# A change to a kernel

A Trainium2 kernel in raw Bass. Each change is traced through the code before it is run; then its result is given, and at the end why.

## The inputs

From the reference program:

~~~python
kernel_name = 'mk_adj_resnorm_d4_adj_r2_5c4e47'
~~~

The reference program's inputs, by name, type and shape:

~~~text
x: float32 [32, 256, 384]
adj: float32 [32, 256, 256]
L0_gnn_Wq: float32 [384, 384]
L0_gnn_bq: float32 [384]
L0_gnn_Wk: float32 [384, 384]
L0_gnn_bk: float32 [384]
L0_gnn_Wv: float32 [384, 384]
L0_gnn_bv: float32 [384]
L0_gnn_beta: float32 []
L1_gnn_Wq: float32 [384, 384]
L1_gnn_Wk: float32 [384, 384]
L1_gnn_Wv: float32 [384, 384]
L1_gnn_bv: float32 [384]
L1_gnn_Wo: float32 [384, 384]
L1_gnn_bo: float32 [384]
L2_gnn_Wl: float32 [2, 384, 384]
L2_gnn_bl: float32 [2, 384]
L2_gnn_Ws: float32 [2, 384, 384]
L2_gnn_bs: float32 [2, 384]
L2_gnn_Wr: float32 [2, 384, 384]
L2_gnn_br: float32 [2, 384]
L2_gnn_ln_w: float32 [2, 384]
L2_gnn_ln_b: float32 [2, 384]
L3_gnn_Wq: float32 [384, 384]
L3_gnn_Wk: float32 [384, 384]
L3_gnn_Wv: float32 [384, 384]
L3_gnn_bv: float32 [384]
L3_gnn_Wo: float32 [384, 384]
L3_gnn_bo: float32 [384]
~~~

## The kernel

This version passes the check below. Parts that the changes do not touch are left out, as marked.

~~~python
from contextlib import ExitStack
import concourse.bass as bass
from concourse import mybir
P = 128
B, N, D, H = 32, 256, 384, 12
HD = D // H
GP = 2
PAIRS = B // GP
QT = N // P
T = GP * QT
TOK = GP * N
KC = D // P
J = P // HD
NH = GP * H
GROUPS = H // J
NPT = 8
NPB = 3
NSH = 3
STAGES = 4
SUBS = 2
UNITS = GP * SUBS
MASKED = 9.0e15
FMAX = 3.4e38
LN_EPS, L2_LN_EPS, L2_SUM_EPS = 1e-5, 1e-12, 1e-10
RSQRT_MAGIC = float(0x5F3759DF)
NEWTON = 3
ALU = mybir.AluOpType
ACT = mybir.ActivationFunctionType
F32 = mybir.dt.float32
F32R = mybir.dt.float32r
I32 = mybir.dt.int32
AX = mybir.AxisListType
ESTIMATE = 3
BEGUN = 2 * QT + ESTIMATE
LAG_T, LAG_PV = 2, 4
NAT, ONT = 4, 9
OUT, SUM, ESTIMATED, APPLY = 0, 1, 4, 7
KEEP_RES, KEEP_EDGE = 4, 2
FOLDS = 4
FOLDED = N // 4
PROJ_AT = {0: (0, 1), 1: (2,), 2: (3, 4), 3: (5,), 4: (6,), 5: (7,), 6: (8,), 8: (9,), 10: (10,)}
PROJ_USES = 3 * KC + QT
K_USE, Q_USE, V_USE = KC, 2 * KC, 3 * KC
HEADS_USE = {False: (3, 4, 5), True: (5, 8, 11)}
END_USE = {False: (6, 7), True: (12, 13, 15, 16, 18, 19)}
ATT_USES = {False: 5, True: 9}
class Sem:
    def __init__(self, handle, credit):
        self.h, self.credit, self.base, self.per = handle, credit, credit, 0
    def at(self, unit, k):
        i, per_iteration, n = unit
        return i * (per_iteration * self.per) + (self.base + n * self.per + k)
def graph(i, n):
    return (i, GP, n)
def of_parity(i, n):
    return (i, 1, n // GP)
def stage_unit(i, u):
    return (i, UNITS, u)
def wait_apart(eng, s, value):
    eng.wait_ge(s.h, value)
    eng.nop(nofuse=True)
class Norm:
    def __init__(self, sb, name):
        self.stats, self.mv = sb(name + "stats", [P, QT, 6]), sb(name + "mv", [P, QT, 2])
        self.var, self.half = sb(name + "var", [P, QT]), sb(name + "half", [P, QT], I32)
        self.rstd = sb(name + "rstd", [P, QT])
# ... lines 67 to 94 left out
        self.xT = sb(n + "xT", [P, 2, KC, N], F32R)
        self.unit_xT = (self.xT, None if self.attn else sb(n + "xT_odd", [P, 2, KC, N], F32R))
# ... lines 97 to 122 left out
            self.hp = sb(n + "hp", [P, 3, T, D])
            self.rows = sb(n + "rows", [P, SUBS, 5, D])
# ... lines 125 to 133 left out
        def row(name):
            return w[name].rearrange("(a d) -> a d", a=1).broadcast_to([P, D])
# ... lines 136 to 141 left out
            for s in range(SUBS):
                for m, name in enumerate(("bl", "bs", "br", "ln_w", "ln_b")):
                    yield self.rows[:, s, m, :], w[n + name][s:s + 1, :].broadcast_to([P, D])
        else:
            yield self.v_bias[:], row(n + "bv")
            yield self.o_bias[:], row(n + "bo")
PRODUCTS = ((0, 0), (0, 1), (0, 2), (1, 0), (1, 2), (1, 1))
EDGES_AT = 4
def halves(eng, half):
    half(-1, 1, False, False, True)
    half(0, 0, False, True, True)
    half(0, 1, True, True, True)
    with eng.Fori(1, PAIRS - 1) as i:
        half(i, 0, True, True, True)
        half(i, 1, True, True, True)
    half(PAIRS - 1, 0, True, True, True)
    half(PAIRS - 1, 1, True, True, False)
    half(PAIRS, 0, True, False, False)
    half(PAIRS, 1, False, False, False)
def units(eng, unit):
    def pair(i, before, last):
        order = [(0, 1), (1, 0), (0, 2), (1, 1)]
        hurried = 1 if isinstance(i, int) and i == 0 else None
        if isinstance(i, int) and i == PAIRS - 1:
            order.remove((0, 2))
            order += [None]
            hurried = 2
        following = [*order[1:], (0, GP + 1) if hurried != 2 else None]
        for u, (this, nxt) in enumerate(zip(order, following), 1):
            unit(i, u, this, nxt, before, last, u == hurried, u - 1 == hurried)
            before, last = this, before
    unit(0, 0, (0, 0), (0, 1), None, None, False, False)
    pair(0, (0, 0), None)
    with eng.Fori(1, PAIRS - 1) as i:
        pair(i, (1, -1), (0, 0))
    pair(PAIRS - 1, (1, -1), (0, 0))
    unit(PAIRS, 1, None, None, None, (1, -1), False, False)
def first_unit(i, n):
    if isinstance(i, int) and GP * i + n == 0:
        return (0, UNITS, 0)
    return (i, UNITS, SUBS * n - 1)
def is_graph(i, n):
    return not isinstance(i, int) or 0 <= GP * i + n < B
def head_at(i, b, s, lag, prev, cur):
    if s >= lag:
        return (b, s - lag) if cur else None
    return (b - 1, s - lag + H) if prev else None
def head_ahead(i, b, s, cur, nxt):
    if s < H - 1:
        return (b, s + 1) if cur else None
    return (b + 1, 0) if nxt else None
def build(nc, x_in, adj_in, w, out):
    ctx = ExitStack()
    with ctx:
        def sb(name, shape, dt=F32):
            return ctx.enter_context(nc.sbuf_tensor(name, shape, dt))
        sems = []
        def sem(name, credit=0):
            sems.append(Sem(ctx.enter_context(nc.semaphore(name)), credit))
            return sems[-1]
        def bank(name):
            return ctx.enter_context(nc.psum_tensor(name, [P, 512], F32))
        proj_ps = [bank(f"proj{r}") for r in range(2)]
        att_ps = [bank(f"att{r}") for r in range(2)]
        sc_ps = [bank(f"scores{r}") for r in range(2)]
        pt_ps = [bank(f"probsT{r}") for r in range(2)]
        ident = sb("ident", [P, P])
        ahead = sb("ahead", [P, P])
        behind = sb("behind", [P, P])
# ... lines 211 to 225 left out
        x_full = sem("x_full")
        proj_hi = sem("proj_hi")
        proj_free = sem("proj_free", 2)
        proj_act = sem("proj_act", 2)
# ... lines 230 to 242 left out
        ln_step = sem("ln_step")
# ... lines 244 to 247 left out
        hp_ready = sem("hp_ready")
        xs = [x_in] + [nc.dram_tensor(f"x_after{n}", (B * N, D), F32, kind="Internal").ap()
                       for n in range(3)] + [out]
        adj_v = adj_in.rearrange("(n b) (q p) k -> b n p q k", b=GP, p=P)
        def nodes(ap):
            return ap.rearrange("(n b q p) d -> b n p q d", b=GP, q=QT, p=P)
# ... lines 254 to 257 left out
        for n, L in enumerate(layers):
            L.first = sum(len(before.mats) for before in layers[:n])
        for L in layers:
            with ExitStack() as own:
                L.alloc(lambda name, shape, dt=F32: own.enter_context(nc.sbuf_tensor(name, shape, dt)), shared)
# ... lines 263 to 294 left out
        def leave(L):
            for s in sems:
                s.base += s.per * PAIRS * (GP if L.attn else UNITS)
                s.per = 0
            for s in (*x_loaded, *adj_loaded, *stored):
                s.base -= 16 * PAIRS * ((GP if L.attn else UNITS) - 1)
            if not L.attn:
                for s in (kept, y_ready):
                    s.base -= PAIRS * (UNITS - GP)
            w_hi.base += len(L.mats)
            w_lo.base += len(L.mats)
            b_loaded.base += 16 * L.n_bias
        def heads_bank(L, n, gr):
            return att_ps[(ATT_USES[L.proj] * (n % GP) + HEADS_USE[L.proj][gr]) % 2]
        def end_bank(L, n, k):
            return att_ps[(ATT_USES[L.proj] * (n % GP) + END_USE[L.proj][k]) % 2]
        def unit_bank(u, k):
            return proj_ps[(9 * u + (*range(5), 8, 5, 6, 7)[k]) % 2]
        def begin():
            for s in sems:
                s.base, s.per = s.credit, 0
        block = ctx.enter_context(nc.Block())
        @block.sync
        def _(sp):
# ... lines 319 to 324 left out
                def load_x(i, n):
                    b = n % GP
                    sp.dma_start(L.x[:, QT * b:QT * b + QT, :], src_x[b][i + n // GP]).then_inc(x_loaded[b].h, 16)
                def load_adj(i, n):
                    b = n % GP
                    sp.dma_start(L.adj[:, QT * b:QT * b + QT, :], adj_v[b][i + n // GP]
                                 ).then_inc(adj_loaded[b].h, 16)
                def load(i, n):
                    load_x(i, n)
                    load_adj(i, n)
                def store(i, n):
                    b = n % GP
                    wait_apart(sp, y_ready, y_ready.at(graph(i, n), 1))
                    sp.dma_start(dst_x[b][i + n // GP], L.y[:, QT * b:QT * b + QT, :]).then_inc(stored[b].h, 16)
                def load_matrix(k):
                    if k >= STAGES:
                        sp.wait_ge(w_lo.h, k - STAGES + 1)
                    sp.dma_start(stage[:, k % STAGES, :, :],
                                 w[all_mats[k]].rearrange("(c p) n -> p c n", p=P)
                                 ).then_inc(w_loaded[k % STAGES].h, 16)
                def load_next(b):
                    sp.wait_ge(stored[b].h, stored[b].at(of_parity(PAIRS, b), 0))
                    sp.dma_start(L.x[:, 0:QT, :], dst_x[b][0]).then_inc(x_loaded[b].h, 16)
                    sp.dma_start(L.adj[:, 0:QT, :], adj_v[b][0]).then_inc(adj_loaded[b].h, 16)
# ... lines 349 to 364 left out
                def half(i, b, prev, cur, nxt):
                    if is_graph(i, b) and is_graph(i, b + GP):
                        wait_apart(sp, kept, kept.at(graph(i, b), 1))
                        wait_apart(sp, edge_ready, edge_ready.at(graph(i, b), 1))
                        wait_apart(sp, proj_full, proj_full.at(graph(i, b), KC))
                        load(i, b + GP)
                    if nxt:
                        g, nb = graph(i, b + 1), (b + 1) % GP
                        wait_apart(sp, proj_free, proj_free.at(g, V_USE))
                        for j in range(J):
                            for r, (first, step) in enumerate(((0, 2), (0, 3), (1, 1))):
                                sp.dma_start(L.kq_stack[HD * r:HD * r + HD, nb, j, :, :, :].bitcast(F32),
                                             L.kq_parts[HD * j:HD * j + HD, first:first + step + 1:step, :, :]
                                             .bitcast(F32)).then_inc(stacked[j].h, 16)
                    if is_graph(i, b - 2):
                        store(i, b - 2)
                        if L.n < 3 and isinstance(i, int) and (i, b) == (PAIRS, 0):
                            load_next(0)
# ... lines 383 to 414 left out
        def _(pool):
# ... lines 416 to 428 left out
            def keep_residual(L, i, n, prev=False):
                g, b = graph(i, n), n % GP
                pool.wait_ge(x_loaded[b].h, x_loaded[b].at(of_parity(i, n), 16))
                if not L.attn:
                    if prev:
                        wait_apart(pool, ln_step, ln_step.at((i, UNITS, SUBS * n - 2), L.sum_steps))
                    pool.nop(nofuse=True)
                    tiles = slice(QT * b, QT * b + QT)
                    g_.tensor_copy(L.res[:, tiles, :], L.x[:, tiles, :]).then_inc(kept.h, 1)
                    return
                if prev:
                    if L.proj:
                        pool.wait_ge(att_free.h, att_free.at(graph(i, n - 2), 3 * QT))
                    else:
                        pool.wait_ge(ln_step.h, ln_step.at(graph(i, n - 2), L.steps - ESTIMATE - 2))
                row = L.o_bias if L.proj else L.v_bias
                for t in range(QT * b, QT * b + QT):
                    ins = g_.tensor_tensor(L.res[:, t, :], L.x[:, t, :], row[:], ALU.add)
                ins.then_inc(kept.h, 1)
# ... lines 448 to 464 left out
            def newton(L, norm, g, estimated, first=0):
                pool.wait_ge(ln_step.h, ln_step.at(g, estimated))
                for step in range(first, first + 4 * NEWTON, 4):
                    g_.tensor_tensor(L.tmp[:], norm.rstd[:], norm.rstd[:], ALU.mult).then_inc(newton_step.h, 1)
                    pool.wait_ge(newton_step.h, newton_step.at(g, step + 1))
                    g_.tensor_tensor(L.tmp[:], L.tmp[:], norm.var[:], ALU.mult).then_inc(newton_step.h, 1)
                    wait_apart(pool, newton_step, newton_step.at(g, step + 2))
                    g_.tensor_scalar(L.tmp[:], L.tmp[:], -0.5, 1.5, ALU.mult, ALU.add).then_inc(newton_step.h, 1)
                    pool.wait_ge(newton_step.h, newton_step.at(g, step + 3))
                    g_.tensor_tensor(norm.rstd[:], norm.rstd[:], L.tmp[:], ALU.mult).then_inc(newton_step.h, 1)
                    pool.wait_ge(newton_step.h, newton_step.at(g, step + 4))
                pool.sem_inc(rstd_ready.h, 1)
            def half(L, i, b, prev, cur, nxt):
                for s in range(H):
                    at = head_ahead(i, b, s, cur, nxt)
                    if at and L.proj:
                        g, h = graph(i, at[0]), at[1]
                        pool.wait_ge(fold_done.h, fold_done.at(g, h))
                        pool.wait_ge(sc_read.h, sc_read.at(g, h + 1))
                        g_.tensor_tensor(L.fold[:], L.shifted[:, h % NSH, :, 0:N // 2],
                                         L.shifted[:, h % NSH, :, N // 2:N], ALU.add).then_inc(fold_half.h, 1)
                        pool.wait_ge(abs_done.h, abs_done.at(g, h // 2 + 1 - FOLDS // 2))
                        pool.wait_ge(fold_half.h, fold_half.at(g, h + 1))
                        g_.tensor_tensor(L.folded[:, h % FOLDS, :, :], L.fold[:, :, 0:FOLDED],
                                         L.fold[:, :, FOLDED:2 * FOLDED], ALU.add).then_inc(fold_done.h, 1)
                    if nxt and s == KEEP_EDGE:
                        keep_edge(L, i, b + 1, prev)
                    if cur and s == KEEP_RES:
                        keep_residual(L, i, b, is_graph(i, b - 2))
                    if is_graph(i, b - 2) and s == ESTIMATED:
                        newton(L, L.norms[0], graph(i, b - 2), L.steps)
            for L in layers:
                enter(L)
                pool.wait_ge(b_loaded.h, b_loaded.base + 16 * L.n_bias)
                if L.n == 0:
                    g_.tensor_scalar(L.neg_beta[:], L.neg_beta[:], -1.0, None, ALU.mult).then_inc(pool_step.h, 1)
                    pool.wait_ge(pool_step.h, 4)
                if L.attn:
                    halves(pool, lambda *a: half(L, *a))
                else:
                    def unit(i, u, this, nxt, before, last, early, done):
                        def biases(ns):
                            for n in ns:
                                q, m = PRODUCTS[n]
                                pool.wait_ge(proj_act.h, proj_act.at(stage_unit(i, u), n + 1))
                                hp = L.hp[:, m, QT * (u % 2) + q, :]
                                g_.tensor_tensor(hp, hp, L.rows[:, this[0], m, :], ALU.add
                                                 ).then_inc(hp_ready.h, 1)
                        gp = stage_unit(i, u - 1)
                        if last and last[0] == 1:
                            newton(L, L.norms[0], stage_unit(i, u - 2), L.steps, 4 * NEWTON)
                        if before:
                            newton(L, L.norms[1], gp, L.first_steps)
                            if before[0] == 0:
                                pool.sem_inc(rstd_ready.h, 1)
                                pool.sem_inc(newton_step.h, 4 * NEWTON)
                        if this:
                            biases(range(len(PRODUCTS)))
                            if this[0] == 0:
                                keep_residual(L, i, this[1], is_graph(i, this[1] - GP))
                    units(pool, unit)
                leave(L)
        @block.tensor
        def _(pe):
# ... lines 529 to 531 left out
            t_ = nc.tensor
            def parts3(ps, lhsT, rhs):
                terms = [(c, a, b) for c in range(KC) for a, b in ((0, 0), (0, 1), (1, 0))]
                for n, (c, a, b) in enumerate(terms):
                    mm = t_.matmul(ps, lhsT(a, c), rhs(b, c), start=n == 0, stop=n == len(terms) - 1)
                return mm
            for L in layers:
# ... lines 539 to 541 left out
                def w_part(m):
                    return lambda a, c: (L.w_hi, L.w_lo)[a][:, m, c, :]
                def transpose_chunk(ps, src, b, c):
                    for q in range(QT):
                        mm = t_.transpose(ps[:, P * q:P * q + P], src[:, QT * b + q, P * c:P * c + P], ident[:])
                    return mm
# ... lines 548 to 568 left out
                def scores(g, b, h):
                    j, c = divmod(h, KC)
                    if c == 0:
                        pe.wait_ge(stacked[j].h, stacked[j].at(g, 16 * 3))
                    pe.wait_ge(sc_read.h, sc_read.at(g, h + 1 - 2))
                    for q in range(QT):
                        mm = t_.matmul(sc_ps[h % 2][:, N * q:N * q + N],
                                       L.kq_stack[:, b, j, 1, c, P * q:P * q + P],
                                       L.kq_stack[:, b, j, 0, c, :], start=True, stop=True)
                    mm.then_inc(sc_full.h, 1)
                def half(i, b, prev, cur, nxt):
                    for s in range(H):
# ... lines 581 to 637 left out
                        if prev and L.proj and s == ONT:
                            pe.wait_ge(att_free.h, att_free.at(graph(i, b - 1), QT))
                            for q in range(QT):
# ... lines 641 to 643 left out
                                for c in range(KC):
                                    mm = t_.transpose(ps[:, P * c:P * c + P], L.o[:, q, P * c:P * c + P], ident[:])
                                mm.then_inc(att_full.h, 1)
                        if is_graph(i, b - 2) and L.proj and OUT <= s < OUT + QT:
                            q = s - OUT
# ... lines 649 to 653 left out
                        if nxt:
                            for u in PROJ_AT.get(s, ()):
                                project(i, b + 1, u)
                def unit(i, u, this, nxt, before, last, early, done):
                    g, gp = stage_unit(i, u), stage_unit(i, u - 1)
                    xT = L.unit_xT[u % 2]
                    def begin_unit(u, what, behind=0):
                        s, n = what
                        b, g = n % GP, stage_unit(i, u)
                        if s == 0:
                            pe.wait_ge(x_loaded[b].h, x_loaded[b].at(of_parity(i, n), 16))
                        else:
                            pe.wait_ge(ln_step.h, ln_step.at(first_unit(i, n), L.steps))
                        for c in range(KC):
                            if c < 2:
                                pe.wait_ge(proj_act.h, proj_act.at(g, c - 2 + behind))
                            else:
                                pe.wait_ge(proj_free.h, proj_free.at(g, 1))
                            transpose_chunk(unit_bank(u - 1, 6 + c), L.h if s else L.x, b, c
                                            ).then_inc(x_full.h, 1)
                    if this and (done or u == 0):
                        begin_unit(u, this, 1)
                    if this:
                        s, n = this
                        pe.wait_ge(proj_free.h, proj_free.at(g, KC))
                        for q in range(QT):
                            pe.wait_ge(exp_done.h, exp_done.at(g, q + 1 - 2))
                            parts3(sc_ps[q][:, 0:N], lambda a, k: xT[:, a, k, P * q:P * q + P],
                                   lambda a, k: xT[:, a, k, :]).then_inc(sc_full.h, 1)
                    if before:
                        pe.wait_ge(att_free.h, att_free.at(gp, 1))
                        pe.wait_ge(hp_ready.h, hp_ready.at(gp, 3 * QT - 1))
                        for it in range(QT):
                            ps = att_ps[(3 * (u - 1) + 1 + it) % 2]
                            for n_, (blk, m, jt) in enumerate([((0, 0, 0), (1, 0, 1), (3, 2, 0)),
                                                               ((2, 0, 1), (4, 2, 0), (5, 2, 1))][it]):
                                mm = t_.matmul(ps[:, 0:D], L.dT[:, blk, :], L.hp[:, m, QT * ((u - 1) % 2) + jt, :],
                                               start=n_ == 0, stop=n_ == 2)
                            mm.then_inc(att_full.h, 1)
                    if this:
                        for k, (q, m) in enumerate(PRODUCTS):
                            if k == EDGES_AT:
                                pe.wait_ge(delta_ready.h, delta_ready.at(g, QT))
                                pe.wait_ge(att_free.h, att_free.at(g, -1))
                                for jt in range(QT):
                                    for it in range(QT):
                                        mm = t_.transpose(att_ps[3 * u % 2][:, N * jt + P * it:N * jt + P * it + P],
                                                          L.delta[:, it, P * jt:P * jt + P], ident[:])
                                mm.then_inc(att_full.h, 1)
                            if k == len(PRODUCTS) - 1 and nxt and not early:
                                begin_unit(u + 1, nxt)
                            if k < len(PRODUCTS) - 1:
                                pe.wait_ge(proj_act.h, proj_act.at(g, k - 1))
                            elif nxt and not early:
                                pe.wait_ge(proj_free.h, proj_free.at(stage_unit(i, u + 1), 2))
                            else:
                                pe.wait_ge(proj_act.h, proj_act.at(g, k))
                            parts3(unit_bank(u, k)[:, 0:D], lambda a, c: xT[:, a, c, P * q:P * q + P],
                                   w_part(3 * s + m)).then_inc(proj_full.h, 1)
                if not L.attn:
                    pe.wait_ge(w_lo.h, w_lo.base + len(L.mats))
                if L.attn:
                    halves(pe, half)
                else:
# ... lines 718 to 720 left out
        def _(act):
# ... lines 722 to 726 left out
            for L in layers:
                enter(L)
                for m in range(len(L.mats)):
                    number = L.first + m
                    act.wait_ge(w_loaded[number % STAGES].h, 16 * (number // STAGES + 1))
                    if L.n and m == 0:
                        act.wait_ge(y_ready.h, y_ready.base)
                    kq = L.attn and m < 2
                    f = -L.scale if L.attn and m == 1 else 1.0
# ... lines 736 to 768 left out
                def half(i, b, prev, cur, nxt):
                    for s in range(H):
                        if nxt:
                            for u in PROJ_AT.get(s - 1, ()):
                                project(i, b + 1, u)
                        if cur:
                            g = graph(i, b)
                            act.wait_ge(sc_read.h, sc_read.at(g, s + 1))
                            act.wait_ge(ptp_full.h, ptp_full.at(g, s + 1 - NPB))
                            for q in range(QT):
                                ins = a_.activation(L.probs[:, s % NPB, q, :], L.shifted[:, s % NSH, q, :],
                                                    ACT.Exp, scale=-1.0, bias=L.negmax[:, H * b + s, q:q + 1],
                                                    accum_out=L.total[:, H * b + s, q:q + 1])
                            ins.then_inc(exp_done.h, 1)
                        if prev and L.proj and s == ONT + 1:
                            for q in range(QT):
                                u = QT + q
                                act.wait_ge(att_full.h, att_full.at(graph(i, b - 1), u + 1))
                                a_.activation(L.onT[:, q, 0, :, :].rearrange("p c n -> p (c n)"),
                                              end_bank(L, b - 1, u)[:, 0:D], ACT.Copy
                                              ).then_inc(att_hi.h, 1)
                        at = head_at(i, b, s, LAG_T, prev, cur)
                        if at and (L.proj or at[1] % 2 == 0):
                            n, h = at
                            act.wait_ge(ptp_full.h, ptp_full.at(graph(i, n), h + 1))
                            a_.activation(L.pT[:, (H * (n % GP) + h) % NPT, :, :].rearrange("p k n -> p (k n)"),
                                          pt_ps[h % 2][:], ACT.Copy).then_inc(pt_act.h, 1)
                        at = head_at(i, b, s, LAG_PV, prev, cur)
                        if at and at[1] % J == J - 1:
                            n, gr = at[0], at[1] // J
                            act.wait_ge(heads_full.h, heads_full.at(graph(i, n), gr + 1))
                            a_.activation(L.oT[:, gr, :], heads_bank(L, n, gr)[:, 0:N],
                                          ACT.Copy).then_inc(oT_ready.h, 1)
                def unit(i, u, this, nxt, before, last, early, done):
                    if not this:
                        return
                    g = stage_unit(i, u)
                    def begin_unit(u):
                        for c in range(KC):
                            act.wait_ge(x_full.h, x_full.at(stage_unit(i, u), c + 1))
                            a_.activation(L.unit_xT[u % 2][:, 0, c, :], unit_bank(u - 1, 6 + c)[:, 0:N], ACT.Copy
                                          ).then_inc(proj_hi.h, 1)
                    if done or u == 0:
                        begin_unit(u)
                    for q in range(QT):
                        act.wait_ge(max_ready.h, max_ready.at(g, q + 1))
                        a_.activation(L.e[:, q, :], sc_ps[q][:, 0:N], ACT.Exp, scale=L.scale,
                                      bias=L.negmax[:, q:q + 1], accum_out=L.total[:, q:q + 1]
                                      ).then_inc(exp_done.h, 1)
                    if not (isinstance(i, int) and i == 0 and u < 2):
                        act.wait_ge(att_free.h, att_free.at(stage_unit(i, u - 2), 1 + QT))
                    for k, (q, m) in enumerate(PRODUCTS):
                        if k == len(PRODUCTS) - 1 and nxt and not early:
                            begin_unit(u + 1)
                        act.wait_ge(proj_full.h, proj_full.at(g, k + 1))
                        a_.activation(L.hp[:, m, QT * (u % 2) + q, :], unit_bank(u, k)[:, 0:D],
                                      ACT.Copy).then_inc(proj_act.h, 1)
                if L.attn:
                    halves(act, half)
                else:
                    units(act, unit)
                leave(L)
        @block.vector
        def _(dve):
# ... lines 833 to 841 left out
            for L in layers:
# ... lines 843 to 864 left out
                dve.wait_ge(b_loaded.h, b_loaded.base + 16 * L.n_bias)
                dve.wait_ge(w_lo.h, w_lo.base + len(L.mats))
                class Chain:
                    def __init__(self, unit, n=0, norm=0):
                        self.unit, self.n, self.norm = unit, n, L.norms[norm]
                    def step(self, ins, wait=True, more=0):
                        self.n += 1 + more
                        ins.then_inc(ln_step.h, 1 + more)
                        if wait:
                            self.wait()
                    def wait(self):
                        wait_apart(dve, ln_step, ln_step.at(self.unit, self.n))
                    def estimate(self, eps):
                        self.wait()
                        self.step(v_.tensor_scalar(self.norm.var[:], self.norm.mv[:, :, 1], eps, None, ALU.add))
                        self.step(v_.tensor_scalar(self.norm.half[:], self.norm.var[:].bitcast(I32), 1, None,
                                                   ALU.logical_shift_right))
                        self.step(v_.tensor_scalar(self.norm.rstd[:].bitcast(I32), self.norm.half[:], -1.0, RSQRT_MAGIC,
                                                   ALU.mult, ALU.add), wait=False)
                    def statistics(self, tiles, eps):
                        for q, tile in enumerate(tiles):
                            self.step(v_.bn_stats(self.norm.stats[:, q, :], tile), wait=q == QT - 1)
                        for q in range(QT):
                            self.step(v_.bn_aggr(self.norm.mv[:, q, :], self.norm.stats[:, q, :]), wait=q == QT - 1)
                        self.estimate(eps)
                    def statistics_of(self, q, tile):
                        self.wait()
                        self.step(v_.bn_stats(self.norm.stats[:, q, :], tile))
                        self.step(v_.bn_aggr(self.norm.mv[:, q, :], self.norm.stats[:, q, :]), wait=False)
                def apply(b):
                    for q in range(QT):
                        tile = L.y[:, QT * b + q, :]
                        ins = v_.tensor_scalar(tile, tile, L.norms[0].mv[:, q, 0:1], L.norms[0].rstd[:, q:q + 1],
                                               ALU.subtract, ALU.mult)
                    ins.then_inc(y_ready.h, 1)
                def y_free(i, n):
                    dve.wait_ge(stored[n % GP].h, stored[n % GP].at(of_parity(i, n), 0))
                def low(dst, ps, hi, bias=None):
                    hi = hi.bitcast(F32)
                    if bias is None:
                        return v_.tensor_tensor(dst, ps, hi, ALU.subtract)
                    return v_.scalar_tensor_tensor(out=dst, in0=ps, scalar=bias, in1=hi,
                                                   op0=ALU.add, op1=ALU.subtract)
# ... lines 908 to 924 left out
                def half(i, b, prev, cur, nxt):
# ... lines 926 to 931 left out
                    for s in range(H):
# ... lines 933 to 1006 left out
                        if prev and L.proj and s == ONT + 1:
                            for q in range(QT):
                                dve.wait_ge(att_hi.h, att_hi.at(gp, q + 1))
                                low(L.onT[:, q, 1, :, :].rearrange("p c n -> p (c n)"),
                                    end_bank(L, b - 1, QT + q)[:, 0:D],
                                    L.onT[:, q, 0, :, :].rearrange("p c n -> p (c n)")).then_inc(att_free.h, 1)
                        at = head_at(i, b, s, LAG_T, prev, cur)
                        if at and not L.proj and at[1] % 2 == 1:
                            n, h = at
                            dve.wait_ge(ptp_full.h, ptp_full.at(graph(i, n), h + 1))
                            v_.tensor_copy(L.pT[:, (H * (n % GP) + h) % NPT, :, :].rearrange("p k n -> p (k n)"),
                                           pt_ps[1][:]).then_inc(pt_dve.h, 1)
                def normalise(i, chain, what):
                    sp_, np_ = what
                    wait_apart(dve, rstd_ready, rstd_ready.at(chain.unit, 1))
                    for q in range(QT):
                        chain.step(v_.scalar_tensor_tensor(
                            out=L.c[:, q, :], in0=L.c[:, q, :], scalar=chain.norm.mv[:, q, 0:1],
                            in1=L.rows[:, sp_, 3, :], op0=ALU.subtract, op1=ALU.mult), wait=q == QT - 1)
                    for q in range(QT):
                        chain.step(v_.scalar_tensor_tensor(
                            out=L.c[:, q, :], in0=L.c[:, q, :], scalar=chain.norm.rstd[:, q:q + 1],
                            in1=L.rows[:, sp_, 4, :], op0=ALU.mult, op1=ALU.add), wait=q == QT - 1)
                    tiles = [QT * (np_ % GP) + q for q in range(QT)]
                    if sp_ == 0:
                        for q, t in enumerate(tiles):
                            chain.step(v_.tensor_scalar(L.h[:, t, :], L.c[:, q, :], 0.0, None, ALU.max),
                                       wait=False, more=BEGUN if q == QT - 1 else 0)
                    else:
                        y_free(i, np_)
                        dve.wait_ge(kept.h, kept.at(graph(i, np_), 1))
                        for q, t in enumerate(tiles):
                            chain.step(v_.scalar_tensor_tensor(
                                out=L.y[:, t, :], in0=L.c[:, q, :], scalar=0.0, in1=L.res[:, t, :],
                                op0=ALU.max, op1=ALU.add), wait=q == QT - 1)
                    assert chain.n == (L.sum_steps if sp_ else L.steps)
                def unit(i, u, this, nxt, before, last, early, done):
                    g, gp = stage_unit(i, u), stage_unit(i, u - 1)
                    def begin_unit(u):
                        xT = L.unit_xT[u % 2]
                        for c in range(KC):
                            dve.wait_ge(proj_hi.h, proj_hi.at(stage_unit(i, u), c + 1))
                            low(xT[:, 1, c, :], unit_bank(u - 1, 6 + c)[:, 0:N], xT[:, 0, c, :]
                                ).then_inc(proj_free.h, 1)
                    if this and (done or u == 0):
                        begin_unit(u)
                    if last and not done:
                        normalise(i, Chain(stage_unit(i, u - 2), L.first_steps, 1), last)
                    if this:
                        for q in range(QT):
                            dve.wait_ge(sc_full.h, sc_full.at(g, q + 1))
                            v_.tensor_reduce(L.rowmax[:, q:q + 1], sc_ps[q][:, 0:N], AX.X, ALU.max
                                             ).then_inc(red_done.h, 1)
                            dve.wait_ge(red_done.h, red_done.at(g, q + 1))
                            v_.tensor_scalar(L.negmax[:, q:q + 1], L.rowmax[:, q:q + 1], -L.scale, None,
                                             ALU.mult).then_inc(max_ready.h, 1)
                    if last and last[0] == 1:
                        ending = Chain(stage_unit(i, u - 2), L.sum_steps)
                        ending.wait()
                        ending.statistics([L.y[:, QT * (last[1] % GP) + q, :] for q in range(QT)], LN_EPS)
                        assert ending.n == L.steps
                    if before:
                        hb = QT * ((u - 1) % 2)
                        chain = Chain(gp, norm=1)
                        dve.wait_ge(d_step.h, d_step.at(gp, 3 * QT))
                        dve.wait_ge(hp_ready.h, hp_ready.at(gp, 3 * QT))
                        for q in range(QT):
                            dve.wait_ge(att_full.h, att_full.at(gp, 2 + q))
                            v_.scalar_tensor_tensor(out=L.c[:, q, :], in0=L.hp[:, 1, hb + q, :],
                                                    scalar=L.diag[:, hb + q:hb + q + 1],
                                                    in1=att_ps[(3 * (u - 1) + 1 + q) % 2][:, 0:D],
                                                    op0=ALU.mult, op1=ALU.add).then_inc(att_free.h, 1)
                    if before:
                        for q in range(QT):
                            dve.wait_ge(att_free.h, att_free.at(gp, 2 + q))
                            chain.step(v_.tensor_scalar(L.c[:, q, :], L.c[:, q, :], L.rdel[:, hb + q:hb + q + 1],
                                                        None, ALU.mult), wait=q == QT - 1)
                        chain.statistics([L.c[:, q, :] for q in range(QT)], L2_LN_EPS)
                        assert chain.n == L.first_steps
                    if this:
                        s, n = this
                        if s == 0:
                            dve.wait_ge(adj_loaded[n % GP].h, adj_loaded[n % GP].at(of_parity(i, n), 16))
# ... lines 1090 to 1095 left out
                        for q in range(QT):
                            t = QT * (u % 2) + q
                            dve.wait_ge(delta_ready.h, delta_ready.at(g, q + 1))
                            v_.tensor_tensor_reduce(L.scr[:], L.delta[:, q, P * q:P * q + P], ident[:], 1.0, 0.0,
                                                    ALU.mult, ALU.add, L.diag[:, t:t + 1]).then_inc(d_step.h, 1)
                            v_.scalar_tensor_tensor(out=L.dsum[:, q:q + 1], in0=L.total[:, q:q + 1],
                                                    scalar=L2_SUM_EPS, in1=L.dsum[:, q:q + 1],
                                                    op0=ALU.mult, op1=ALU.add).then_inc(d_step.h, 1)
                            dve.wait_ge(d_step.h, d_step.at(g, 3 * q + 2))
                            v_.reciprocal(L.rdel[:, t:t + 1], L.dsum[:, q:q + 1]).then_inc(d_step.h, 1)
                    if this:
                        dve.wait_ge(att_full.h, att_full.at(g, 1))
                        def block_of(jt, it):
                            return att_ps[3 * u % 2][:, N * jt + P * it:N * jt + P * it + P]
# ... lines 1110 to 1127 left out
def kernel(**inputs):
# ... lines 1129 to 1133 left out
    def give(name, a):
        a = np.ascontiguousarray(a)
        arrays[name] = a
        aps[name] = nc.dram_tensor(name, a.shape, mybir.dt.from_np(a.dtype), kind="ExternalInput").ap()
# ... lines 1138 to 1148 left out
        elif name in ("L0_gnn_bk", "L0_gnn_bq"):
# ... lines 1150 to 1154 left out
    out = nc.dram_tensor("out", (B * N, D), F32, kind="ExternalOutput").ap()
# ... lines 1156 to 1159 left out
~~~

## The check

Each version is built for the chip and then run in the instruction-level simulator with its race detector on. The run must end, and the outputs must be finite and agree with the reference within bounds. A version can fail by a data race, a semaphore race, a deadlock, NaN or inf, wrong values, a read of memory that it has not written, or a refusal by the build. The simulator fills memory that was never written with NaN and refuses most reads of bytes that still belong to an earlier tile.

## Change 1, to the kernel above

~~~diff
--- before.py
+++ after.py
@@ -33,7 +33,7 @@
 ESTIMATE = 3
 BEGUN = 2 * QT + ESTIMATE
 LAG_T, LAG_PV = 2, 4
-NAT, ONT = 4, 9
+NAT, ONT = 4, 8
 OUT, SUM, ESTIMATED, APPLY = 0, 1, 4, 7
 KEEP_RES, KEEP_EDGE = 4, 2
 FOLDS = 4
@@ -145,8 +145,10 @@
         else:
             yield self.v_bias[:], row(n + "bv")
             yield self.o_bias[:], row(n + "bo")
-PRODUCTS = ((0, 0), (0, 1), (0, 2), (1, 0), (1, 2), (1, 1))
+PRODUCTS = ((0, 0), (0, 2), (1, 0), (1, 2), (0, 1), (1, 1))
 EDGES_AT = 4
+NEXT_AT = 4
+BIASES_FIRST = 1
 def halves(eng, half):
     half(-1, 1, False, False, True)
     half(0, 0, False, True, True)
@@ -308,8 +310,8 @@
             return att_ps[(ATT_USES[L.proj] * (n % GP) + HEADS_USE[L.proj][gr]) % 2]
         def end_bank(L, n, k):
             return att_ps[(ATT_USES[L.proj] * (n % GP) + END_USE[L.proj][k]) % 2]
-        def unit_bank(u, k):
-            return proj_ps[(9 * u + (*range(5), 8, 5, 6, 7)[k]) % 2]
+        def unit_x(c):
+            return pt_ps[c // 2][:, N * (c % 2):N * (c % 2) + N]
         def begin():
             for s in sems:
                 s.base, s.per = s.credit, 0
@@ -513,13 +515,15 @@
                         gp = stage_unit(i, u - 1)
                         if last and last[0] == 1:
                             newton(L, L.norms[0], stage_unit(i, u - 2), L.steps, 4 * NEWTON)
+                        if this:
+                            biases(range(BIASES_FIRST))
                         if before:
                             newton(L, L.norms[1], gp, L.first_steps)
                             if before[0] == 0:
                                 pool.sem_inc(rstd_ready.h, 1)
                                 pool.sem_inc(newton_step.h, 4 * NEWTON)
                         if this:
-                            biases(range(len(PRODUCTS)))
+                            biases(range(BIASES_FIRST, len(PRODUCTS)))
                             if this[0] == 0:
                                 keep_residual(L, i, this[1], is_graph(i, this[1] - GP))
                     units(pool, unit)
@@ -657,22 +661,21 @@
                 def unit(i, u, this, nxt, before, last, early, done):
                     g, gp = stage_unit(i, u), stage_unit(i, u - 1)
                     xT = L.unit_xT[u % 2]
-                    def begin_unit(u, what, behind=0):
+                    def begin_unit(u, what):
                         s, n = what
                         b, g = n % GP, stage_unit(i, u)
                         if s == 0:
                             pe.wait_ge(x_loaded[b].h, x_loaded[b].at(of_parity(i, n), 16))
                         else:
                             pe.wait_ge(ln_step.h, ln_step.at(first_unit(i, n), L.steps))
+                        pe.wait_ge(proj_free.h, proj_free.at(g, 0))
                         for c in range(KC):
-                            if c < 2:
-                                pe.wait_ge(proj_act.h, proj_act.at(g, c - 2 + behind))
-                            else:
-                                pe.wait_ge(proj_free.h, proj_free.at(g, 1))
-                            transpose_chunk(unit_bank(u - 1, 6 + c), L.h if s else L.x, b, c
-                                            ).then_inc(x_full.h, 1)
+                            for q in range(QT):
+                                mm = t_.transpose(unit_x(c)[:, P * q:P * q + P],
+                                                  (L.h if s else L.x)[:, QT * b + q, P * c:P * c + P], ident[:])
+                            mm.then_inc(x_full.h, 1)
                     if this and (done or u == 0):
-                        begin_unit(u, this, 1)
+                        begin_unit(u, this)
                     if this:
                         s, n = this
                         pe.wait_ge(proj_free.h, proj_free.at(g, KC))
@@ -682,7 +685,7 @@
                                    lambda a, k: xT[:, a, k, :]).then_inc(sc_full.h, 1)
                     if before:
                         pe.wait_ge(att_free.h, att_free.at(gp, 1))
-                        pe.wait_ge(hp_ready.h, hp_ready.at(gp, 3 * QT - 1))
+                        pe.wait_ge(hp_ready.h, hp_ready.at(gp, 2 * QT))
                         for it in range(QT):
                             ps = att_ps[(3 * (u - 1) + 1 + it) % 2]
                             for n_, (blk, m, jt) in enumerate([((0, 0, 0), (1, 0, 1), (3, 2, 0)),
@@ -700,15 +703,10 @@
                                         mm = t_.transpose(att_ps[3 * u % 2][:, N * jt + P * it:N * jt + P * it + P],
                                                           L.delta[:, it, P * jt:P * jt + P], ident[:])
                                 mm.then_inc(att_full.h, 1)
-                            if k == len(PRODUCTS) - 1 and nxt and not early:
+                            if k == NEXT_AT and nxt and not early:
                                 begin_unit(u + 1, nxt)
-                            if k < len(PRODUCTS) - 1:
-                                pe.wait_ge(proj_act.h, proj_act.at(g, k - 1))
-                            elif nxt and not early:
-                                pe.wait_ge(proj_free.h, proj_free.at(stage_unit(i, u + 1), 2))
-                            else:
-                                pe.wait_ge(proj_act.h, proj_act.at(g, k))
-                            parts3(unit_bank(u, k)[:, 0:D], lambda a, c: xT[:, a, c, P * q:P * q + P],
+                            pe.wait_ge(proj_act.h, proj_act.at(g, k - 1))
+                            parts3(proj_ps[k % 2][:, 0:D], lambda a, c: xT[:, a, c, P * q:P * q + P],
                                    w_part(3 * s + m)).then_inc(proj_full.h, 1)
                 if not L.attn:
                     pe.wait_ge(w_lo.h, w_lo.base + len(L.mats))
@@ -805,8 +803,8 @@
                     g = stage_unit(i, u)
                     def begin_unit(u):
                         for c in range(KC):
-                            act.wait_ge(x_full.h, x_full.at(stage_unit(i, u), c + 1))
-                            a_.activation(L.unit_xT[u % 2][:, 0, c, :], unit_bank(u - 1, 6 + c)[:, 0:N], ACT.Copy
+                            act.wait_ge(x_full.h, x_full.at(stage_unit(i, u), max(c + 1, 2)))
+                            a_.activation(L.unit_xT[u % 2][:, 0, c, :], unit_x(c), ACT.Copy
                                           ).then_inc(proj_hi.h, 1)
                     if done or u == 0:
                         begin_unit(u)
@@ -818,10 +816,10 @@
                     if not (isinstance(i, int) and i == 0 and u < 2):
                         act.wait_ge(att_free.h, att_free.at(stage_unit(i, u - 2), 1 + QT))
                     for k, (q, m) in enumerate(PRODUCTS):
-                        if k == len(PRODUCTS) - 1 and nxt and not early:
+                        if k == NEXT_AT and nxt and not early:
                             begin_unit(u + 1)
                         act.wait_ge(proj_full.h, proj_full.at(g, k + 1))
-                        a_.activation(L.hp[:, m, QT * (u % 2) + q, :], unit_bank(u, k)[:, 0:D],
+                        a_.activation(L.hp[:, m, QT * (u % 2) + q, :], proj_ps[k % 2][:, 0:D],
                                       ACT.Copy).then_inc(proj_act.h, 1)
                 if L.attn:
                     halves(act, half)
@@ -872,8 +870,8 @@
                         ins.then_inc(ln_step.h, 1 + more)
                         if wait:
                             self.wait()
-                    def wait(self):
-                        wait_apart(dve, ln_step, ln_step.at(self.unit, self.n))
+                    def wait(self, but=0):
+                        wait_apart(dve, ln_step, ln_step.at(self.unit, self.n - but))
                     def estimate(self, eps):
                         self.wait()
                         self.step(v_.tensor_scalar(self.norm.var[:], self.norm.mv[:, :, 1], eps, None, ALU.add))
@@ -883,9 +881,11 @@
                                                    ALU.mult, ALU.add), wait=False)
                     def statistics(self, tiles, eps):
                         for q, tile in enumerate(tiles):
-                            self.step(v_.bn_stats(self.norm.stats[:, q, :], tile), wait=q == QT - 1)
+                            self.wait(1)
+                            self.step(v_.bn_stats(self.norm.stats[:, q, :], tile), wait=False)
                         for q in range(QT):
-                            self.step(v_.bn_aggr(self.norm.mv[:, q, :], self.norm.stats[:, q, :]), wait=q == QT - 1)
+                            self.wait(1)
+                            self.step(v_.bn_aggr(self.norm.mv[:, q, :], self.norm.stats[:, q, :]), wait=False)
                         self.estimate(eps)
                     def statistics_of(self, q, tile):
                         self.wait()
@@ -1022,23 +1022,26 @@
                     for q in range(QT):
                         chain.step(v_.scalar_tensor_tensor(
                             out=L.c[:, q, :], in0=L.c[:, q, :], scalar=chain.norm.mv[:, q, 0:1],
-                            in1=L.rows[:, sp_, 3, :], op0=ALU.subtract, op1=ALU.mult), wait=q == QT - 1)
+                            in1=L.rows[:, sp_, 3, :], op0=ALU.subtract, op1=ALU.mult), wait=False)
                     for q in range(QT):
+                        chain.wait(1)
                         chain.step(v_.scalar_tensor_tensor(
                             out=L.c[:, q, :], in0=L.c[:, q, :], scalar=chain.norm.rstd[:, q:q + 1],
-                            in1=L.rows[:, sp_, 4, :], op0=ALU.mult, op1=ALU.add), wait=q == QT - 1)
+                            in1=L.rows[:, sp_, 4, :], op0=ALU.mult, op1=ALU.add), wait=False)
                     tiles = [QT * (np_ % GP) + q for q in range(QT)]
                     if sp_ == 0:
                         for q, t in enumerate(tiles):
+                            chain.wait(1)
                             chain.step(v_.tensor_scalar(L.h[:, t, :], L.c[:, q, :], 0.0, None, ALU.max),
                                        wait=False, more=BEGUN if q == QT - 1 else 0)
                     else:
                         y_free(i, np_)
                         dve.wait_ge(kept.h, kept.at(graph(i, np_), 1))
                         for q, t in enumerate(tiles):
+                            chain.wait(1)
                             chain.step(v_.scalar_tensor_tensor(
                                 out=L.y[:, t, :], in0=L.c[:, q, :], scalar=0.0, in1=L.res[:, t, :],
-                                op0=ALU.max, op1=ALU.add), wait=q == QT - 1)
+                                op0=ALU.max, op1=ALU.add), wait=False)
                     assert chain.n == (L.sum_steps if sp_ else L.steps)
                 def unit(i, u, this, nxt, before, last, early, done):
                     g, gp = stage_unit(i, u), stage_unit(i, u - 1)
@@ -1046,7 +1049,7 @@
                         xT = L.unit_xT[u % 2]
                         for c in range(KC):
                             dve.wait_ge(proj_hi.h, proj_hi.at(stage_unit(i, u), c + 1))
-                            low(xT[:, 1, c, :], unit_bank(u - 1, 6 + c)[:, 0:N], xT[:, 0, c, :]
+                            low(xT[:, 1, c, :], unit_x(c), xT[:, 0, c, :]
                                 ).then_inc(proj_free.h, 1)
                     if this and (done or u == 0):
                         begin_unit(u)
@@ -1062,7 +1065,6 @@
                                              ALU.mult).then_inc(max_ready.h, 1)
                     if last and last[0] == 1:
                         ending = Chain(stage_unit(i, u - 2), L.sum_steps)
-                        ending.wait()
                         ending.statistics([L.y[:, QT * (last[1] % GP) + q, :] for q in range(QT)], LN_EPS)
                         assert ending.n == L.steps
                     if before:
@@ -1080,7 +1082,7 @@
                         for q in range(QT):
                             dve.wait_ge(att_free.h, att_free.at(gp, 2 + q))
                             chain.step(v_.tensor_scalar(L.c[:, q, :], L.c[:, q, :], L.rdel[:, hb + q:hb + q + 1],
-                                                        None, ALU.mult), wait=q == QT - 1)
+                                                        None, ALU.mult), wait=False)
                         chain.statistics([L.c[:, q, :] for q in range(QT)], L2_LN_EPS)
                         assert chain.n == L.first_steps
                     if this:
~~~

### Trace

1. The diff, hunk by hunk.
 - `ONT` goes from 9 to 8. This moves the `L.o` transposes on the tensor engine and the `onT` copies on scalar and vector.
 - `PRODUCTS` becomes (0,0),(0,2),(1,0),(1,2),(0,1),(1,1), with new `NEXT_AT = 4` and `BIASES_FIRST = 1`.
 - `unit_bank` is replaced by `unit_x(c)`, in `pt_ps[c // 2]`. Product banks become `proj_ps[k % 2]`.
 - Pool adds bias 0 before the second `newton`, the rest after.
 - PE `begin_unit` waits `proj_free.at(g, 0)` and writes `unit_x`. The `hp_ready` wait drops from 5 to 4. The next unit begins at k = 4, and product waits are all `proj_act.at(g, k - 1)`.
 - ACT reads `unit_x` after `max(c + 1, 2)` and begins the next unit at k = 4.
 - DVE gains `wait(but)`. `statistics`, `normalise`, the ending chain and the `rdel` multiply wait one step behind. `low` reads `unit_x`.

2. `ONT = 8`. The att bank uses of a projecting layer are heads 5, 8, 11 and ends 12, 13, 15, 16, 18, 19, with 9 per graph. ACT reads head groups when `at[1] % J == J - 1`: s = 7, s = 11 and s = 3 of the next half. The next graph's groups are uses 14, 17 and 20. The transposes are uses 15 and 16, so they belong between s = 7 and s = 11. Both 8 and 9 lie there. The data is guarded by `att_free.at(graph(i, b - 1), QT)`. ACT and DVE follow at s = 9 through `att_full` and `att_hi`. The PE lines 641 to 643 and the DVE work on `L.o` are left out and are not guessed at.

3. Does the earlier PE read of `hp` see finished biases? It uses (m, jt) = (0,0), (0,1), (2,0), (2,1). In the new order these are products 0, 2, 1 and 3. `hp_ready.at(gp, 2 * QT)` is 4, exactly those four. DVE reads m = 1 after `hp_ready.at(gp, 3 * QT)`, all six. ACT overwrites slot u % 2 only after `att_free.at(stage_unit(i, u - 2), 1 + QT)`, which follows DVE's read and the PE product. The new order fits the new count.

4. Product banks. Product k writes bank k % 2 and waits for k - 1 copies of this unit. For k = 2 that is one copy, so product 0 has left bank 0. For k = 5 it is four copies, so product 3 has left bank 1. For k = 0, `at(g, -1)` means five copies of the previous unit, so product 4 has left bank 0. For k = 1, `at(g, 0)` means all six. ACT uses the same `proj_ps[k % 2]`. These hold across the loop edge since nothing depends on u any more.

5. Reuse of `pt_ps`. Could the first transposes of a non-attention layer overwrite attention data? PE first waits `w_lo` for all matrices. Those follow ACT's split, which comes after `act.wait_ge(y_ready.h, y_ready.base)`, so every graph of the earlier layer is done. Inside a layer, `proj_free.at(g, 0)` means that three `low` reads of the previous unit finished, and each followed its ACT read through `proj_hi`. In the other direction, attention starts after the same `y_ready` wait.

6. Layout of `unit_x`: c = 0 is bank 0 columns 0:256, c = 1 is bank 0 columns 256:512, c = 2 is bank 1 columns 0:256. PE writes c = 0, 1, 2 in order. ACT waits for 2, 2, 3 of `x_full`, so it never reads bank 0 while PE writes c = 1. Nor does DVE, which waits `proj_hi`. The transposes are fp32 and accumulate nothing, so sharing a bank loses no sum.

7. Can ACT and DVE touch bank 0 together? After ACT's c = 0 copy, `proj_hi` is 1 and DVE's `low` may read columns 0:256. ACT goes straight on to c = 1, whose wait of 2 is already met, and reads columns 256:512. Nothing separates these reads. The Trainium skill's PSUM page says that two engines reading one bank × quadrant at once raise a collision, reads included. So this is a real hazard on silicon. For the check, the accesses are both reads, on disjoint columns, with no write between. A detector of conflicting accesses needs a writer. Whether this simulator also models read against read is not shown. This stays open as the main risk.

8. Deadlock around k = 4. PE for unit u: products 0 to 3, edges after `delta_ready.at(g, QT)`, then three transposes, then product 4 after `proj_act.at(g, 3)`. ACT copies products 0 to 3, waits `x_full`, copies x, then waits for product 4. PE needs no copy of product 4 to do the transposes, and ACT has already supplied three copies. For i = 1, u = 1, nxt = (1,0) needs `ln_step` of unit -1 of that iteration, which DVE normalises at the start of u = 1 (`last and not done`). For u = 3, nxt = (1,1) needs unit 1, also normalised at the start of u = 3. In iteration 0 u = 1 and the last iteration's u = 2, `early` leaves the start to the following unit. DVE's own tail call is left out. The printed waits before it need nothing from products 4 and 5.

9. Pool order. Bias 0 of unit u waits one copy, which needs PE product 0. That needs `hp_ready.at(gp, 4)` and `att_free.at(gp, 1)`, both from earlier work. Newton of gp is needed by DVE's `normalise` in the next unit or in an early tail, after product 0 is possible. No loop arises, and increments remain six a unit in the same order.

10. DVE chains. The `rdel` multiplies are steps 1 and 2. `wait(1)` with n = 2 gives 1, so c tile 0 is ready for `bn_stats` 0. With n = 3 it gives 2, tile 1. With n = 4 and 5 it gives 3 and 4, so each `bn_aggr` has its own stats. `estimate` waits for all. In `normalise` the steps are a0 a1 b0 b1 c0 c1: before b0 the wait covers a0, before b1 a1, before c0 b0, before c1 b1. The ending chain starts at `sum_steps`: its first wait covers y tile 0, its second y tile 1, which replaces the removed `ending.wait()`.

11. Could one step's increment stand in for another's? The skill's PSUM page states that VectorE's queue is strict FIFO, and all printed `ln_step` increments come from DVE. The kernel already waits `att_free.at(gp, 2 + q)` behind two issued increments. Step totals do not change, so the asserts still hold. With the final wait of an s = 1 `normalise` gone, L.c is next written in the `before` block, after the ending chain has waited past those steps.

12. The `unit_xT` halves. ACT writes slot (u + 1) % 2 earlier now. Its last reader is PE in unit u - 1. The awaited `x_full` comes from transposes behind those matmuls, and matmuls complete in program order. Scores wait `proj_free.at(g, KC)`, so both parts are complete.

13. Weighing. Data dependences, counts, bank rotation and progress all close on printed lines. The riskiest new access is DVE's `low` on `unit_x(0)` beside ACT's copy of `unit_x(1)` in `pt_ps[0]`. Writes there are closed by `max(c + 1, 2)` and `proj_free.at(g, 0)`, but the two reads are not separated. If the detector counts read against read in one bank, this version fails first there as B. Otherwise the forecast is a pass.

Verdict before the run: it passes the check (chance of passing: 62 in 100).

### Result

The version failed with a data race.

~~~text
PsumBankConflict: PSUM bank conflict (core 0): DVE READ(probsT0) and the earlier Activation READ(probsT0) both use PSUM bank 6, partitions 0-31, and nothing orders them: the earlier instruction is Activation instruction #3073 and engine DVE is only synchronized with Activation instructions through #3072.
Prior Instruction I-12002 : ACT Activation wait:S[x_full]>=2 out=[dt.float32r@L2_xT_set+256:[[1536, 128], [1, 256]]] in=[dt.float32@probsT0_set+256:[[512, 128], [1, 256]], 0, 1, 0] func=ActivationFunctionType.Copy  update:S[proj_hi]++1
Current Instruction I-15460 : DVE TensorTensor wait:S[proj_hi]>=577 out=[dt.float32r@L2_xT_set+768:[[1536, 128], [1, 256]]] in=[dt.float32@probsT0_set:[[512, 128], [1, 256]], dt.float32@L2_xT_set:[[1536, 128], [1, 256]]] op=AluOpType.subtract  update:S[proj_free]++1
~~~

## Trying a fix

Step 7 found this fault: Activation READ(probsT0) at column 256 is `unit_x(1)`, and DVE READ(probsT0) at column 0 is `unit_x(0)`. `S[proj_hi]>=577` orders Activation instructions only through #3072. The first `low` has to wait for both bank-0 copies; the new layout stays.

~~~diff
--- before.py
+++ after.py
@@ -1049,5 +1049,5 @@
                         xT = L.unit_xT[u % 2]
                         for c in range(KC):
-                            dve.wait_ge(proj_hi.h, proj_hi.at(stage_unit(i, u), c + 1))
+                            dve.wait_ge(proj_hi.h, proj_hi.at(stage_unit(i, u), max(c + 1, 2)))
                             low(xT[:, 1, c, :], unit_x(c), xT[:, 0, c, :]
                                 ).then_inc(proj_free.h, 1)
~~~

With thresholds 2, 2 and 3, both scalar copies leave `pt_ps[0]` before either bank-0 `low` reads it; the third copy uses `pt_ps[1]`, and its `low` waits for it. The two scalar copies need no `low` of this unit, so no cycle arises, and all increments stay. The failure came at an early non-attention unit, so it may hide faults in the shortened vector waits or the left-out tail. The printed order there closes. Chance of passing: 82 in 100.

The patched version passed the check.

The run confirms that `max(c + 1, 2)` at the vector engine's wait is enough for the check; the patched version was not run on a chip. The patch cures the fault. It gives up only the overlap of `low` on chunk 0 with the scalar copy of chunk 1, which the shared bank forbids. No run tested the shortened vector waits or `ONT = 8` alone. The forecast's "early non-attention unit" rests on counts in left-out lines. Its "The printed order there closes" cannot cover the vector engine's tail, whose lines are not printed; only the passing run speaks for that part.

## Why change 1 failed

The Trainium skill's PSUM page states the deciding rule: two engines on one bank × quadrant collide, reads against reads included, even at disjoint columns, with status 1004 and wrong read data. Where the two reads overlap in time, a chip can raise that error and return wrong data too. Before the change, `unit_bank(u - 1, 6 + c)` put successive chunks in alternate `proj_ps` banks, and the tensor engine's wait for `proj_free.at(g, 1)` kept chunk 2, which shares chunk 0's bank, behind the first `low`. With both, a vector wait of `c + 1` was enough.

The trace in hindsight. Step 7 found the exact pair and the right rule, then left it open with "A detector of conflicting accesses needs a writer." That sentence was assumed; no printed line supports it. The check's text does not say that one of the accesses must be a write, while the PSUM page counts reads against reads. That made a failure the better forecast. Step 13 repeated the doubt and ranked a pass above the one access pair that it had shown to be unordered. Its claim that data dependences and progress "all close on printed lines" is also too strong, since steps 2 and 8 set left-out lines aside.

Step 6 is sound for PE against the readers, but it says nothing of reader against reader.

Step 11 uses strict FIFO only for the order of `ln_step` increments, and that holds. The data need the waits as well: FIFO order alone does not make a same-engine read-after-write safe: the Trainium skill's VectorE page measures stale reads between consecutive DVE ops, and says that a semaphore or one intervening DVE op removes them. Where the change shortens a wait, the chain still waits on the producing step and has one op between. The patched version keeps those waits and passed.

To carry over. When a change packs two PSUM tiles into one bank, compare the waits of every pair of engines that touch either half, readers against readers included. Where both touch the same quadrant, one engine's access to its half must be ordered before or after the other engine's access to the other half. Here the vector engine waits until the scalar engine has finished the second half.
